# A change to a kernel

A Trainium2 kernel in raw Bass. Each change is traced through the code before it is run; then its result is given, and at the end why.

## The inputs

The reference program's inputs, by name, type and shape:

~~~text
x: float32 [8, 112, 512]
ctx_2048: float32 [8, 375, 512]
itok_BxS_0_1023: int32 [8, 112]
L0_attn_q1_w: float32 [512, 512]
L0_attn_k1_w: float32 [512, 512]
L0_attn_q2_w: float32 [512, 512]
L0_attn_k2_w: float32 [512, 512]
L0_attn_v_w: float32 [512, 512]
L0_attn_o_w: float32 [512, 512]
L0_attn_lambda_param: float32 [16]
L0_xattn_W_kvc: float32 [512, 128]
L0_xattn_W_dq: float32 [512, 192]
L0_xattn_W_uq: float32 [192, 2048]
L0_xattn_W_qr: float32 [192, 1024]
L0_xattn_W_uk: float32 [128, 2048]
L0_xattn_W_kr: float32 [128, 64]
L0_xattn_W_uv: float32 [128, 2048]
L0_xattn_W_o: float32 [2048, 512]
L0_ffn_w_gate: float32 [1408, 512]
L0_ffn_w_up: float32 [1408, 512]
L0_ffn_w_down: float32 [512, 1408]
L0_ffn_up_reorder_index: int32 [512]
L0_ffn_down_reorder_index: int32 [1408]
~~~

## The kernel

This version passes the check below. Parts that the changes do not touch are left out, as marked.

~~~python
from contextlib import ExitStack
import numpy as np
import concourse.bass as bass
from concourse import mybir
ALU = mybir.AluOpType
ACT = mybir.ActivationFunctionType
F32 = mybir.dt.float32
BF16 = mybir.dt.bfloat16
I32 = mybir.dt.int32
U32 = mybir.dt.uint32
AX = mybir.AxisListType
P = 128
B, T, D = 8, 112, 512
DC = D // P
NH, HD = 16, 32
HG = 4
NJ = NH // HG
NPROJ = 5
LK = 375
KTILES, KROWS = 3, 125
KVC, QC, ROPE, XHD = 128, 192, 64, 128
QH = QC // 2
# ... lines 23 to 27 left out
TROWS = LK + 1
# ... lines 29 to 31 left out
FCH = [(0, 512), (512, 512), (1024, 384)]
# ... lines 33 to 45 left out
class Chain:
    def __init__(self, eng, sem):
        self.eng, self.sem, self.base, self.n = eng, sem, 0, 0
# ... lines 49 to 54 left out
    def turned(self, start, steps, per):
        assert self.n == per, (self.n, per)
# ... lines 57 to 126 left out
def build(nc, a, out):
# ... lines 128 to 130 left out
    with top:
        def sem(name):
            return top.enter_context(nc.semaphore(name))
# ... lines 134 to 139 left out
        wdq = keep("wdq", [P, DC, QC])
        wqn = keep("wqn", [QH, 2, NH, XHD])
        gate_w = keep("gate_w", [P, DC, F], BF16)
        up_w = keep("up_w", [P, DC, F], BF16)
# ... lines 144 to 169 left out
        idx_out = sem("idx_out")
        idx_go = sem("idx_go")
        pool_chain = sem("pool_chain")
        count = Chain(nc.gpsimd, pool_chain)
        def fetch(pool, b, half, i):
            pool.tensor_copy(idx_b[half][:], row_idx[:, bass.ds(b * NT, NT)]).then_inc(idx_out, 1)
            pool.wait_ge(idx_out, b + 1)
            pool.sem_inc(idx_go, 1)
            for t in range(NT):
                pool.indirect_dma_start(rows_kv[half][:, t, :], None, table[:],
                                        bass.IndirectOffsetOnAxis(idx_b[half][:, t:t + 1], 0))\
                    .then_inc(rows_in[half], 16)
            pool.wait_ge(rows_in[half], 16 * NT * (i + 1))
            pool.sem_inc(idx_go, 1)
            k = rows_kv[half][:, :, KVC:KW].rearrange("p t (s r) -> p t s r", s=2)
            pool.tensor_tensor(turned[:, :, 0, :], k[:, :, 1, :], sin_q[:, :, 0, :], ALU.mult)
            count(pool.tensor_tensor(turned[:, :, 1, :], k[:, :, 0, :], sin_q[:, :, 1, :], ALU.mult))
            count(pool.tensor_tensor(k, k, cos_q[:], ALU.mult))
            pool.tensor_tensor(k, k, turned[:], ALU.add).then_inc(rows_rot, 1)
        NORM_STEPS = (range(0, B - 1), range(B - 1, B))
        def norm_variance(dve, step):
            bs = NORM_STEPS[step]
            for b in bs:
                last = dve.bn_aggr(mv[:, b, :], stats[:, b, :])
            chain(last)
            chain(dve.tensor_scalar(rstd[:, bs[0]:bs[-1] + 1], mv[:, bs[0]:bs[-1] + 1, 1], EPS, None, ALU.add))
            dve.nop().then_inc(var_set, 1)
        def norm_deviation(act, before, step):
            bs = NORM_STEPS[step]
            act.wait_ge(var_set, before + step + 1)
            act.activation(rstd[:, bs[0]:bs[-1] + 1], rstd[:, bs[0]:bs[-1] + 1], ACT.Sqrt).then_inc(std_set, 1)
        def normalise_x(dve, before, step, done=None):
            bs = NORM_STEPS[step]
            dve.wait_ge(std_set, before + step + 1)
            chain(dve.reciprocal(rstd[:, bs[0]:bs[-1] + 1], rstd[:, bs[0]:bs[-1] + 1]))
            for b in bs:
                last = dve.tensor_scalar(x_all[:, b, :], x_all[:, b, :], mv[:, b, 0:1], rstd[:, b:b + 1],
                                         ALU.subtract, ALU.mult)
                if done is not None:
                    last.then_inc(done, 1)
            if done is None:
                chain(last)
        weights = top.enter_context(ExitStack())
        w_in = weights.enter_context(nc.sbuf_tensor("w_in", [P, NPROJ, DC, D], F32))
        order = weights.enter_context(nc.sbuf_tensor("order", [P, FC], I32))
        order_c = [weights.enter_context(nc.sbuf_tensor(f"order_c{k}", [P, 1], I32)) for k in range(2)]
        EARLY = B // 2
        w_in_sem = sem("w_in_sem")
        w_out_sem = sem("w_out_sem")
        with ExitStack() as st:
            def sb(name, shape, dt=F32):
                return st.enter_context(nc.sbuf_tensor(name, shape, dt))
            def ps(name, shape, dt=F32):
                return st.enter_context(nc.psum_tensor(name, shape, dt))
            ctx_uq = sb("ctx_uq", [P, NH * QC])
            ctx_t = [ctx_uq[:, k * DC * LK:(k + 1) * DC * LK].rearrange("p (c n) -> p c n", c=DC) for k in range(2)]
            wuq_t = ctx_uq[:].rearrange("p (h n) -> p h n", h=NH)
            wuk_t = sb("wuk_t", [P, NH, KVC])
            wkvx = sb("wkvx", [P, DC, 2 * P])
            wkvc_t = sb("wkvc_t", [P, D])
            wkr2 = sb("wkr2", [P, 2 * ROPE])
            rope_k = sb("rope_k", [KROWS, KTILES, 2 * ROPE])
            key_rows = [sb(f"key_rows{k}", [KROWS, KTILES, KW]) for k in range(2)]
            rot = sb("rot", [KROWS, KTILES, 2 * ROPE])
            mean_row = [sb(f"mean_row{k}", [1, KW]) for k in range(2)]
            pieces = Pieces(sb, sem, chain, ident, "", DOWN_LO, (2 * D, F), 3)
            seg_i = sb("seg_i", [T, B * NG], I32)
            seg_k = sb("seg_k", [P, B * NT], I32)
            seg_f = sb("seg_f", [P, B * NT])
            row_c = sb("row_c", [P, 2])
            row_base = sb("row_base", [P, B * NT])
            key_ps = ps("key_ps", [P, 2, 1024])
            join_ps = ps("join_ps", [P, 2, 512])
            mean_ps = join_ps[0:1, 1, 0:KW]
            piece_ps = ps("piece_ps", [P, 2, 512])
            ctx_in = [sem(f"ctx_in{k}") for k in range(2)]
            key_mm = sem("key_mm")
            mean_mm = sem("mean_mm")
            kvc_out = sem("kvc_out")
            rope_out = sem("rope_out")
            mean_out = sem("mean_out")
            table_out = [sem(f"table_out{k}") for k in range(2)]
            wuq_in = sem("wuq_in")
            join_mm = sem("join_mm")
            join_out = sem("join_out")
            ones_set = sem("ones_set")
# ... lines 256 to 261 stand in the diff
                return key_ps[0:KROWS, half, 0:768].rearrange("p (k n) -> p k n", k=KTILES)
            @block.sync
            def _(sp):
                for t_, n_ in ((wkvc_t, "w_kvc_t"), (wkr2, "w_kr2")):
                    sp.dma_start(t_[:], a[n_]).then_inc(weights_in, 16)
                sp.dma_start(wkvx[:, :, 0:P], a["w_kvc"]).then_inc(weights_in, 16)
                sp.dma_start(ctx_t[0], a["ctx_t"][0]).then_inc(ctx_in[0], 16)
                for t_, n_ in ((ident, "ident"), (identb, "identb"), (off_mask, "off_mask"),
                               (rope_k, "rope_k"), (row_c, "row_c"), (row_base, "row_base"),
                               (seg_i, "seg_rows"), (seg_k, "seg_keys")):
                    sp.dma_start(t_[:], a[n_]).then_inc(consts_in, 16)
                sp.dma_start(ctx_t[1], a["ctx_t"][1]).then_inc(ctx_in[1], 16)
                def store_keys(b, half):
                    sp.wait_ge(kvc_out, b + 1)
                    sp.wait_ge(rope_out, b + 1)
                    sp.dma_start(table_rows[b, 0:LK].rearrange("(k p) n -> p k n", k=KTILES),
                                 key_rows[half][:]).then_inc(table_out[half], 16)
                def store_mean(b, half):
                    sp.wait_ge(mean_out, b + 1)
                    sp.dma_start(table_rows[b, LK:TROWS], mean_row[half][:]).then_inc(table_out[half], 16)
                def turn(b, half, first=False):
                    sp.wait_ge(key_mm, b + 1)
                    sp.dma_start(ctx_t[half], a["ctx_t"][b + 2]).then_inc(ctx_in[half], 16)
                    if not first:
                        sp.dma_start(w_in[:, bass.ds(b - 1, 1)], a["w_in"][bass.ds(b - 1, 1)]
                                     .rearrange("m p c n -> p m c n")).then_inc(w_in_sem, 16)
                    store_keys(b, half)
                    if not first:
                        store_mean(b - 1, 1 - half)
                turn(0, 0, True)
                turn(1, 1)
                with sp.Fori(1, B // 2 - 1) as i:
# ... lines 294 to 303 stand in the diff
                sp.dma_start(x_all[:], a["x"].rearrange("b t d -> t b d")).then_inc(x_in, 16)
                sp.dma_start(wdq[:], a["w_dq"]).then_inc(xwq_in, 16)
                for half in range(2):
                    sp.wait_ge(table_out[half], B // 2 * KV_DMAS)
            @block.gpsimd
            def _(pool):
                pool.memset(ones[:], 1.0).then_inc(ones_set, 1)
                pool.dma_start(order[:], a["order"]).then_inc(ord_in, 16)
                pool.wait_ge(ord_in, 16)
                pieces.gather(pool, order, order_c[0], 0, 0, GU, a)
                pool.dma_start(pieces.raw[DOWN][:], a["w_down"][0]).then_inc(pieces.raw_in[DOWN], 16)
                with pool.Fori(1, EARLY) as i:
                    pool.wait_ge(pieces.scaled, 4 * i - 2)
                    pool.sem_inc(pieces.gathers, 1)
                    pieces.gather(pool, order, order_c[0], i, i, GU, a)
                    pool.wait_ge(pieces.scaled, 4 * i)
                    pool.sem_inc(pieces.gathers, 1)
                    pool.dma_start(pieces.raw[DOWN][:], a["w_down"][i]).then_inc(pieces.raw_in[DOWN], 16)
            @block.scalar
            def _(act):
                act.sem_inc(pieces.piece_out, 2)
                act.wait_ge(join_mm, 1)
                act.activation(wkvx[:, :, P:2 * P], join_ps[:, 0, :].rearrange("p (c n) -> p c n", c=DC),
                               ACT.Copy).then_inc(join_out, 1)
                def scale_pair(b, kind):
                    for m, (at, end) in enumerate(COLS[kind]):
                        src = pieces.raw[GU][:, m * D:(m + 1) * D] if kind == GU else pieces.raw[DOWN][:, at:end]
                        pieces.scale(act, 2 * b + m, src, m, m if kind == GU else 2)
                def store_pair(b, i, kind):
                    for m, (at, end) in enumerate(COLS[kind]):
                        cols = bass.ds(i * P, P)
                        if kind == GU:
                            w, s = (gate_w, gate_s) if m == 0 else (up_w, up_s)
                            pieces.store(act, 2 * b + m, D, piece_ps[:, m, :], w[:, :, cols], s[:, cols])
                        else:
                            pieces.store(act, 2 * b + m, end - at, piece_ps[:, m, :],
                                         down_w[:, at // P:end // P, cols], down_s[:, cols] if m == 0 else None)
                def store_mean(b, half):
                    act.wait_ge(mean_mm, b + 1)
                    act.activation(mean_row[half][:], mean_ps, ACT.Copy, scale=1.0 / LK).then_inc(mean_out, 1)
                def turn(b, half, i, peeled=False):
                    scale_pair(b, half)
                    act.wait_ge(key_mm, b + 1)
                    if not peeled:
                        act.wait_ge(table_out[half], i * KV_DMAS)
                    act.activation(key_rows[half][:, :, 0:KVC], keys_of(half)[:, :, 0:KVC],
                                   ACT.Copy).then_inc(kvc_out, 1)
                    if not (peeled and half == 0):
                        store_mean(b - 1, 1 - half)
                        store_pair(b - 1, i - 1 + half, 1 - half)
                turn(0, 0, 0, True)
                turn(1, 1, 0, True)
                with act.Fori(1, B // 2) as i:
                    for half in range(2):
                        turn(2 * i + half, half, i)
                store_mean(B - 1, 1)
                store_pair(B - 1, EARLY - 1, DOWN)
                for k in range(NH // 2):
                    act.wait_ge(join_mm, k + 2)
                    act.activation(wqn[:, :, 2 * k:2 * k + 2, :],
                                   join_ps[0:QH, k % 2, :].rearrange("p (h j n) -> p j h n", h=2, j=2),
                                   ACT.Copy).then_inc(join_out, 1)
            @block.tensor
            def _(pe):
                pe.sem_inc(pieces.piece_mm, 2)
                pe.wait_ge(weights_in, 16 * 3)
                for c in range(DC):
                    mm = pe.matmul(join_ps[:, 0, c * P:(c + 1) * P], wkvc_t[:, c * P:(c + 1) * P], wkr2[:],
                                   start=True, stop=True)
                mm.then_inc(join_mm, 1)
                pe.wait_ge(join_out, 1)
                pe.wait_ge(ones_set, 1)
                def mean(b, half, first=False):
                    pe.wait_ge(kvc_out, b + 1)
                    pe.wait_ge(rope_out, b + 1)
                    if not first:
                        pe.wait_ge(mean_out, b)
                    for k in range(KTILES):
                        mm = pe.matmul(mean_ps, ones[0:KROWS, 0:1], key_rows[half][:, k, :],
                                       start=(k == 0), stop=(k == KTILES - 1))
                    mm.then_inc(mean_mm, 1)
                def turn_pair(b, kind):
                    for m, (at, end) in enumerate(COLS[kind]):
                        pe.wait_ge(pieces.piece_out, 2 * b + m + 1)
                        pieces.transpose(pe, 2 * b + m, end - at, m, piece_ps[:, m, :], identb, ones,
                                         kind == GU or m == 0)
                def turn(b, half, i, first=False):
                    pe.wait_ge(ctx_in[half], 16 * (i + 1))
                    if not (isinstance(b, int) and b < 2):
                        pe.wait_ge(rope_out, b - 1)
                    for k in range(KTILES):
                        for c in range(DC):
                            mm = pe.matmul(key_ps[0:KROWS, half, k * 256:(k + 1) * 256],
                                           ctx_t[half][:, c, k * KROWS:(k + 1) * KROWS], wkvx[:, c, :],
                                           start=(c == 0), stop=(c == DC - 1))
                    mm.then_inc(key_mm, 1)
                    if not first:
                        mean(b - 1, 1 - half, isinstance(b, int) and b == 1)
                        turn_pair(b - 1, 1 - half)
                turn(0, 0, 0, True)
                pe.wait_ge(consts_in, 16 * 8)
                turn(1, 1, 0)
                with pe.Fori(1, B // 2) as i:
                    for half in range(2):
# ... lines 408 to 418 stand in the diff
                            mm = pe.matmul(join_ps[0:QH, k % 2, n * P:(n + 1) * P],
                                           wuq_t[:, 2 * k + h, j * QH:(j + 1) * QH], wuk_t[:, 2 * k + h, :],
                                           start=True, stop=True)
                    mm.then_inc(join_mm, 1)
            @block.vector
            def _(dve):
                dve.sem_inc(pieces.quant, 2)
                def pair(b, kind, count, first=False):
                    raw = pieces.raw[kind]
                    if kind == GU:
                        dve.wait_ge(pieces.raw_in[GU], 32 * count)
                        pieces.inverse(dve, raw[:, 0:D], 0)
                        if not first:
                            pieces.round(dve, 2 * b - 1, F - DOWN_LO, 1)
                        pieces.inverse(dve, raw[:, D:2 * D], 1)
                        pieces.round(dve, 2 * b, D, 0, 0)
                    else:
                        dve.wait_ge(pieces.raw_in[DOWN], 16 * count)
                        pieces.inverse(dve, raw[:], 2, 2)
                        pieces.round(dve, 2 * b - 1, D, 1, 1)
                        pieces.round(dve, 2 * b, DOWN_LO, 0, 2)
                def rotate_keys(b, half, i, peeled=False):
                    if not peeled:
                        dve.wait_ge(table_out[half], i * KV_DMAS)
                    dve.wait_ge(kvc_out, b + 1)
                    chain(dve.tensor_tensor(rot[:], keys_of(half)[:, :, KVC:KVC + 2 * ROPE], rope_k[:], ALU.mult))
                    dve.tensor_tensor(key_rows[half][:, :, KVC:KW], rot[:, :, 0:ROPE], rot[:, :, ROPE:2 * ROPE],
                                      ALU.add).then_inc(rope_out, 1)
                dve.wait_ge(consts_in, 16 * 8)
                pair(0, GU, 1, True)
                rotate_keys(0, 0, 0, True)
                pair(1, DOWN, 1)
                rotate_keys(1, 1, 0, True)
                PER = (3 + 3 + 2 + 2) + (3 + 2 + 2) + 2
                start = chain.value
                with dve.Fori(1, B // 2) as i:
                    chain.turn(start, i - 1, PER)
                    for kind in (GU, DOWN):
                        pair(2 * i + kind, kind, i + 1)
                        rotate_keys(2 * i + kind, kind, i)
                chain.turned(start, B // 2 - 1, PER)
                pieces.round(dve, 2 * B - 1, F - DOWN_LO, 1)
                chain(dve.tensor_copy(seg_f[:], seg_k[:]))
                chain(dve.tensor_scalar(seg_f[:], seg_f[:], row_c[:, 0:1], 0.0, ALU.add, ALU.max))
                chain(dve.tensor_scalar(seg_f[:], seg_f[:], float(LK - 1), row_c[:, 1:2], ALU.min, ALU.mult))
                chain(dve.tensor_tensor(row_idx[:], seg_f[:], row_base[:], ALU.add))
                chain(dve.tensor_copy(seg_rows[:], seg_i[:]))
        with ExitStack() as st:
            def sb(name, shape, dt=F32):
                return st.enter_context(nc.sbuf_tensor(name, shape, dt))
            def ps(name, shape, dt=F32):
                return st.enter_context(nc.psum_tensor(name, shape, dt))
            w_out = sb("w_out", [P, DC, D])
            x_t = [sb(f"x_t{k}", [P, DC, T]) for k in range(2)]
            qk = [[sb(f"qk{m}{k}", [P, NJ, T]) for k in range(2)] for m in range(4)]
            v = [sb(f"v{k}", [T, D]) for k in range(2)]
            prob = [sb(f"prob{k}", [T, HG, 2, T]) for k in range(2)]
            att = [sb(f"att{k}", [T, HG, T]) for k in range(2)]
            att_t = [sb(f"att_t{k}", [T, HG, T]) for k in range(2)]
            o_t = sb("o_t", [P, NJ, T])
            lam = sb("lam", [T, NJ, HG])
            smax = sb("smax", [T, HG, 2])
            ssum = sb("ssum", [T, HG, 2])
            sinv = sb("sinv", [T, HG, 2])
            gu = Pieces(sb, sem, chain, ident, "gu_", D, (2 * D, 2 * D), 2)
            assert EARLY + B - 1 == FC
            proj_ps = ps("proj_ps", [P, 2, 512])
            score_ps = ps("score_ps", [T, HG, 512])
            att_ps = ps("att_ps", [T, 512])
            o_ps = ps("o_ps", [P, 512])
            lam_in = sem("lam_in")
            xt_in = [sem(f"xt_in{k}") for k in range(2)]
            proj_mm = sem("proj_mm")
            proj_out = sem("proj_out")
            score_mm = sem("score_mm")
            score_sub = sem("score_sub")
            prob_exp = sem("prob_exp")
            att_set = sem("att_set")
            att_turn = sem("att_turn")
            att_out = sem("att_out")
# ... lines 499 to 507 left out
            def _(sp):
# ... lines 509 to 514 left out
                with sp.Fori(1, B // 2) as i:
# ... lines 516 to 520 left out
            def _(pool):
                for half in range(2):
                    gu.gather(pool, order, order_c[half], EARLY + half, half, half, a)
                with pool.Fori(1, (B - 2) // 2) as i:
# ... lines 525 to 535 left out
            def _(pe):
                def project(b, half, i, m, bank):
                    if m == 0:
                        pe.wait_ge(xt_in[half], 16 * (i + 1))
                    if m == V:
                        for c in range(DC):
                            mm = pe.matmul(proj_ps[0:T, bank, :], x_t[half][:, c, :], w_in[:, V, c, :],
                                           start=(c == 0), stop=(c == DC - 1))
                    else:
                        for j in range(NJ):
                            for c in range(DC):
                                mm = pe.matmul(proj_ps[:, bank, j * T:(j + 1) * T],
                                               w_in[:, m, c, j * P:(j + 1) * P], x_t[half][:, c, :],
                                               start=(c == 0), stop=(c == DC - 1))
# ... lines 550 to 589 left out
                def batch(b, half, i, first=False, last=False):
                    def ahead(m, bank):
                        if not last:
                            project(b + 1, 1 - half, i + half, m, bank)
                    scores(b, half, 0, first)
                    if not first:
                        turn(b - 1, 2)
                    project(b, half, i, V, 0)
                    if not (first or last):
                        pe.wait_ge(gu.piece_out, 2 * b + 1)
                    ahead(0, 1)
                    if not first:
                        heads_out(b - 1, 1 - half, 2)
                    scores(b, half, 1)
                    if not first:
                        turn(b - 1, 3)
                    pe.wait_ge(proj_out, projected(b, V))
                    ahead(1, 0)
                    if not first:
                        if last:
                            pe.wait_ge(gu.piece_out, 2 * b + 1)
                        else:
                            pe.wait_ge(proj_out, projected(b + 1, 0))
                        piece(2 * b - 1, 1)
                        heads_out(b - 1, 1 - half, 3)
                    scores(b, half, 2)
                    turn(b, 0, first)
                    if not last:
                        pe.wait_ge(proj_out, projected(b + 1, 1))
                    if not first:
                        join_heads(b - 1)
                        if not last:
                            pe.wait_ge(gu.piece_out, 2 * b + 2)
                    ahead(2, 1)
                    heads_out(b, half, 0, first)
                    scores(b, half, 3)
                    turn(b, 1)
                    if not first:
                        pe.wait_ge(y_out, b)
                    ahead(3, 0)
                    if not last:
                        pe.wait_ge(proj_out, projected(b + 1, 2))
                        piece(2 * b, 0)
                    heads_out(b, half, 1)
# ... lines 634 to 642 left out
                with pe.Fori(1, B // 2 - 1) as i:
# ... lines 644 to 652 left out
            def _(act):
# ... lines 654 to 676 left out
                def batch(b, half, first=False, last=False):
                    def ahead(m, bank):
                        if not last:
                            store(b + 1, 1 - half, m, bank)
                    if not first:
                        store_att(b - 1, 2)
                    exp(b, 0)
                    store(b, half, V, 0)
                    ahead(0, 1)
                    if not first:
                        store_att(b - 1, 3)
                    exp(b, 1)
                    if not last:
                        scale_piece(b, half, 0)
                    ahead(1, 0)
                    if not first:
                        store_piece(b - 1, 1, up_w, up_s)
                        store_heads(b - 1)
                    store_att(b, 0)
                    exp(b, 2)
                    ahead(2, 1)
                    store_att(b, 1)
                    exp(b, 3)
                    ahead(3, 0)
                    if not last:
                        scale_piece(b, half, 1)
                        store_piece(b, 0, gate_w, gate_s)
# ... lines 704 to 708 left out
                with act.Fori(1, B // 2 - 1) as i:
# ... lines 710 to 719 left out
            def _(dve):
# ... lines 721 to 744 left out
                def batch(b, half, i, first=False, last=False):
                    shift(b, 0)
                    if not first:
                        combine(b - 1, 3)
                    if not last:
                        inverse(b, half, i, 0)
                    shift(b, 1)
                    combine(b, 0)
                    if not last:
                        gu.round(dve, 2 * b, D, 0, 0)
                    shift(b, 2)
                    combine(b, 1)
                    if not first:
                        add_y(b - 1)
                    if last:
                        norm_variance(dve, 0)
                    else:
                        inverse(b, half, i, 1)
                    shift(b, 3)
                    combine(b, 2)
                    if not last:
                        gu.round(dve, 2 * b + 1, D, 1, 1)
# ... lines 767 to 773 left out
                with dve.Fori(1, B // 2 - 1) as i:
# ... lines 775 to 790 left out
        xq_t = keep("xq_t", [P, B, DC, T], BF16)
        xq_s = keep("xq_s", [T, B])
        with ExitStack() as st:
# ... lines 794 to 797 left out
            wvo = sb("wvo", [P, NH, D])
            wuv_t = sb("wuv_t", [P, NH, KVC])
            wqr = sb("wqr", [QH, 2, NH * ROPE])
            q_all = sb("q_all", [P, 2, T, NH])
            k_t = sb("k_t", [P, 2, NG * GK])
            x_b = sb("x_b", [T, D])
            xb_t = sb("xb_t", [P, DC, T])
# ... lines 805 to 809 left out
            oc_t = sb("oc_t", [P, NG, GQ, NH])
# ... lines 811 to 846 left out
            assert len(START) % RING == 0 and len(TURN) % RING == 0
# ... lines 848 to 858 left out
            def last_user(b, m):
                back, n = 0, m - RING
                while True:
# ... lines 862 to 868 left out
                    else:
                        assert back == 0
# ... lines 871 to 878 left out
            def _(pool):
# ... lines 880 to 884 left out
                with pool.Fori(1, B // 2) as i:
# ... lines 886 to 895 left out
            def _(pe):
# ... lines 897 to 905 left out
                def turn_x(b, m, batch, direct=False):
# ... lines 907 to 910 left out
                    for c in range(DC):
                        mm = pe.transpose(r[:, c * T:(c + 1) * T], x[:, c * P:(c + 1) * P], ident[0:T, 0:T])
                    mm.then_inc(fill, 1)
                def make_qc(b, m):
                    r = bank(b, m)
                    stored(b, m - 1)
                    for j in range(2):
                        for c in range(DC):
                            mm = pe.matmul(r[0:QH, j * T:(j + 1) * T], wdq[:, c, j * QH:(j + 1) * QH], xb_t[:, c, :],
                                           start=(c == 0), stop=(c == DC - 1))
# ... lines 921 to 976 left out
                def join_heads(b):
# ... lines 978 to 980 left out
                    for h in range(NH):
                        mm = pe.matmul(r[0:T, :], oc[:, :, h], wvo[:, h, :], start=(h == 0), stop=(h == NH - 1))
                    mm.then_inc(fill, 1)
                def turn_rounded_x(b, m, batch):
                    r = bank(b, m)
                    pe.wait_ge(xq_set, batch + 1)
                    for c in range(DC):
# ... lines 988 to 1012 left out
                for h in range(NH):
# ... lines 1014 to 1017 left out
                pe.wait_ge(vo_out, NH)
                turn(0, 0)
                turn(1, 1)
                with pe.Fori(1, LOOPED // 2) as i:
# ... lines 1022 to 1034 left out
            def _(act):
# ... lines 1036 to 1041 left out
                def store_x(b, m):
                    store(b, m, xb_t[:], width=DC * T, u=DC)
# ... lines 1044 to 1071 left out
                def store_rounded_x(b, m, batch):
                    act.wait_ge(fill, filled(b, m))
                    src = ring[:, m % RING, :].bitcast(BF16)[:, 0:DC * P].rearrange("p (c t) -> p c t", c=DC)
# ... lines 1075 to 1083 left out
                for h in range(NH):
                    act.wait_ge(vo_mm, h + 1)
                    act.activation(wvo[:, h, :], s_ps[:, (h % 2) * 512:(h % 2 + 1) * 512], ACT.Copy).then_inc(vo_out, 1)
                with act.Fori(0, LOOPED) as b:
# ... lines 1088 to 1111 left out
            def _(dve):
# ... lines 1113 to 1119 left out
                def window(b):
# ... lines 1121 to 1124 left out
                    chain(dve.scalar_tensor_tensor(outside[:], mask[:], float(LK - 1), outside[:], ALU.is_gt, ALU.max))
# ... lines 1126 to 1164 left out
                    chain(magic_add(dve, xy, xmag))
                    magic_sub(dve, xq[:], xy, xmag).then_inc(xq_set, 1)
                chain(dve.tensor_scalar(windowed[:], seg_rows[:], 0.0, None, ALU.is_ge))
                chain(dve.scalar_tensor_tensor(windowed[:], seg_rows[:], float(LK - 1 + SPAN - 1), windowed[:],
                                               ALU.is_le, ALU.mult))
                dve.wait_ge(pads_set, 2)
                window(0)
                rotary_queries(-1, AHEAD0 + 6)
                shift(0)
                window(1)
                normalise(0)
                rotary_queries(-1, AHEAD1 + 7)
                start = chain.value
                PER = 2 + 4 + 2 + 1 + 8 + 2
                with dve.Fori(0, LOOPED) as b:
                    chain.turn(start, b, PER)
                    shift(b + 1)
                    window(b + 2)
                    normalise(b + 1)
                    add_y(b)
                    normalise_and_round(b)
                    rotary_queries(b, QR)
                chain.turned(start, LOOPED, PER)
                shift(B - 1)
                normalise(B - 1)
                add_y(B - 2)
                normalise_and_round(B - 2)
                add_y(B - 1)
                normalise_and_round(B - 1, last=True)
        if STOP == 2:
            dump(nc, x_all, out)
            return
        with ExitStack() as st:
            def sb(name, shape, dt=F32):
                return st.enter_context(nc.sbuf_tensor(name, shape, dt))
            def ps(name, shape, dt=F32):
                return st.enter_context(nc.psum_tensor(name, shape, dt))
            gate = sb("gate", [T, 2, 512])
            upv = sb("upv", [T, 2, 512])
            hid = [sb(f"hid{k}", [T, F]) for k in range(2)]
            hy = sb("hy", [T, F])
            hmag = sb("hmag", [T, F])
            hq = sb("hq", [T, F], BF16)
            hq_t = sb("hq_t", [P, FC, T], BF16)
            ysum = sb("ysum", [T, D])
            xs_b = [sb(f"xs_b{k}", [T, 1]) for k in range(2)]
            hs = [sb(f"hs{k}", [T, 4]) for k in range(2)]
            gu_ps = ps("gu_ps", [T, 2, 2, 512])
            ht_ps = ps("ht_ps", [P, 2048], BF16)
            y3_ps = ps("y3_ps", [T, 512])
            gu_mm = sem("gu_mm")
            gu_out = sem("gu_out")
            gate_set = sem("gate_set")
            silu_out = sem("silu_out")
            hid_go = sem("hid_go")
            hid_set = sem("hid_set")
            hinv_set = sem("hinv_set")
            h_scaled = sem("h_scaled")
            hq_set = sem("hq_set")
            ht_mm = sem("ht_mm")
            ht_out = sem("ht_out")
            y3_mm = sem("y3_mm")
            y3_out = sem("y3_out")
            normed = sem("normed")
            stored = sem("stored")
            NCH = len(FCH)
            block = st.enter_context(nc.Block())
            @block.sync
            def _(sp):
                for b in range(B):
                    sp.wait_ge(normed, b + 1)
                    sp.dma_start(out[b], x_all[:, b, :]).then_inc(stored, 16)
                sp.wait_ge(stored, 16 * B)
            @block.tensor
            def _(pe):
                def gate_up(b, half, n):
                    at, width = FCH[n]
                    pe.wait_ge(gu_out, NCH * b + n + 1)
                    for m, w in enumerate((gate_w, up_w)):
                        for c in range(DC):
# ... lines 1245 to 1257 stand in the diff
                    for c in range(FC):
                        mm = pe.matmul(y3_ps[:], hq_t[:, c, :], down_w[:, c, :], start=(c == 0), stop=(c == FC - 1))
# ... lines 1260 to 1273 stand in the diff
                    g = gate[:, (NCH * half + n) % 2, 0:FCH[n][1]]
                    act.wait_ge(gate_set, NCH * b + n + 1)
                    act.activation(g, g, ACT.Silu).then_inc(silu_out, 1)
                def batch(b, half, last=False):
                    act.wait_ge(hinv_set, b + 1)
                    act.activation(hmag[:], hid[half][:], ACT.Copy, scale=hs[half][:, 3:4])
                    act.activation(hy[:], hid[half][:], ACT.Copy, scale=hs[half][:, 2:3]).then_inc(h_scaled, 1)
                    if not last:
                        for n in range(NCH):
                            silu(b + 1, 1 - half, n)
                    act.wait_ge(ht_mm, b + 1)
                    act.activation(hq_t[:], ht_ps[:, 0:FC * P].rearrange("p (c t) -> p c t", c=FC)[:, :, 0:T],
                                   ACT.Copy).then_inc(ht_out, 1)
                act.sem_inc(h_scaled, 2)
                for n in range(NCH):
                    silu(0, 0, n)
                with act.Fori(0, B // 2 - 1) as i:
                    for half in range(2):
                        batch(2 * i + half, half)
                batch(B - 2, 0)
                batch(B - 1, 1, True)
                norm_deviation(act, 2 + B, 0)
                norm_deviation(act, 2 + B, 1)
            @block.gpsimd
            def _(pool):
                def hidden(b, half, n):
                    at, width = FCH[n]
                    k = (NCH * half + n) % 2
                    if n == 0:
                        pool.wait_ge(h_scaled, b + 1)
                    pool.wait_ge(silu_out, NCH * b + n + 1)
                    pool.wait_ge(gu_out, NCH * b + n + 3)
                    pool.sem_inc(hid_go, 1)
                    pool.tensor_tensor(hid[half][:, at:at + width], gate[:, k, 0:width], upv[:, k, 0:width],
                                       ALU.mult).then_inc(hid_set, 1)
                pool.sem_inc(hid_set, 2)
                with pool.Fori(0, B // 2) as i:
                    for half in range(2):
                        for n in range(NCH):
                            hidden(2 * i + half, half, n)
            @block.vector
            def _(dve):
                def scales(b, half):
                    s, at = hs[half], FCH[-1][0]
                    dve.wait_ge(hid_set, NCH * b + NCH + 1)
                    dve.tensor_reduce(s[:, 0:1], hid[half][:, 0:at], AX.X, ALU.max, apply_absolute_value=True)
                    dve.wait_ge(hid_set, NCH * b + NCH + 2)
                    chain(dve.tensor_reduce(s[:, 1:2], hid[half][:, at:F], AX.X, ALU.max, apply_absolute_value=True))
                    chain(dve.tensor_scalar(s[:, 1:2], s[:, 1:2], s[:, 0:1], 1.0 / FP8_MAX, ALU.max, ALU.mult))
                    chain(dve.reciprocal(s[:, 2:3], s[:, 1:2]))
                    dve.tensor_scalar(s[:, 3:4], s[:, 2:3], 2.0 ** 20, None, ALU.mult).then_inc(hinv_set, 1)
                def round_to(q, y, mag, signal):
                    chain(magic_bits(dve, mag[:].bitcast(U32)))
                    chain(magic_add(dve, y[:], mag[:]))
                    magic_sub(dve, q[:], y[:], mag[:]).then_inc(signal, 1)
                def gated(b, half, n):
                    at, width = FCH[n]
                    k = (NCH * half + n) % 2
                    if n == 0:
                        chain(dve.tensor_copy(xs_b[half][:], xq_s[:, bass.ds(b, 1)]))
                    dve.wait_ge(gu_mm, NCH * b + n + 1)
                    dve.wait_ge(hid_set, NCH * b + n + 1)
                    dve.scalar_tensor_tensor(gate[:, k, 0:width], gu_ps[:, k, 0, 0:width], xs_b[half][:, 0:1],
                                             gate_s[:, at:at + width], ALU.mult, ALU.mult).then_inc(gate_set, 1)
                    dve.scalar_tensor_tensor(upv[:, k, 0:width], gu_ps[:, k, 1, 0:width], xs_b[half][:, 0:1],
                                             up_s[:, at:at + width], ALU.mult, ALU.mult).then_inc(gu_out, 1)
                def add_y(b, half):
                    dve.wait_ge(y3_mm, b + 1)
                    chain(dve.scalar_tensor_tensor(ysum[:], y3_ps[:], hs[half][:, 1:2], down_s[:], ALU.mult, ALU.mult))
                    dve.nop().then_inc(y3_out, 1)
                    x = x_all[:, b, :]
                    chain(dve.tensor_tensor(x, x, ysum[:], ALU.add))
                    chain(dve.bn_stats(stats[:, b, :], x))
                def batch(b, half, first=False, last=False):
                    gated(b, half, 2)
                    scales(b, half)
                    if not last:
                        gated(b + 1, 1 - half, 0)
                        gated(b + 1, 1 - half, 1)
                    if not first:
                        add_y(b - 1, 1 - half)
                    dve.wait_ge(h_scaled, b + 3)
                    round_to(hq, hy, hmag, hq_set)
# ... lines 1357 to 1364 left out
                with dve.Fori(1, B // 2 - 1) as i:
# ... lines 1366 to 1376 left out
def rope_tables():
    half = ROPE // 2
    inv_freq = (np.float32(1.0) / np.float32(10000.0) ** (np.arange(half, dtype=np.float32) / np.float32(half)))
    ang = np.arange(LK, dtype=np.float32)[:, None] * inv_freq.astype(np.float32)
    c, s = np.cos(ang), np.sin(ang)
    return np.concatenate([c, c, -s, s], axis=1).astype(np.float32)
def kernel(x, ctx_2048, itok_BxS_0_1023, L0_attn_q1_w, L0_attn_k1_w, L0_attn_q2_w, L0_attn_k2_w, L0_attn_v_w,
# ... lines 1384 to 1401 left out
    query = np.arange(T) // NH
# ... lines 1403 to 1405 left out
    base = np.arange(B)[None, :] * TROWS + np.where(in_span, 0, LK)[:, None]
    base = np.repeat(np.concatenate([base, base]), NT, axis=1).astype(np.float32)
    groups = seg.reshape(B, NG, GQ)
    seg_rows = np.repeat(groups.transpose(2, 0, 1).reshape(GQ, B * NG), NH, axis=0)
# ... lines 1410 to 1414 left out
    arrays = {
        "x": x,
        "x_t": x.reshape(B, T, DC, P).transpose(0, 3, 2, 1),
# ... lines 1418 to 1421 left out
        "ctx_t": ctx.reshape(B, LK, DC, P).transpose(0, 3, 2, 1),
# ... lines 1423 to 1425 left out
        "w_uq_t": uq.reshape(QC, NH, XHD).transpose(2, 1, 0), "w_uk_t": uk.reshape(KVC, NH, XHD).transpose(2, 1, 0),
        "w_qr": qr.reshape(2, QH, NH * ROPE).transpose(1, 0, 2), "cos_q": cos_q, "sin_q": sin_q,
        "w_uv_t": uv.reshape(KVC, NH, XHD).transpose(2, 1, 0), "w_o": rows(np.asarray(L0_xattn_W_o)),
        "w_gate": np.asarray(L0_ffn_w_gate), "w_up": np.asarray(L0_ffn_w_up),
        "w_down": np.asarray(L0_ffn_w_down).reshape(DC, P, F),
# ... lines 1431 to 1444 left out
~~~

## The check

Each version is built for the chip and then run in the instruction-level simulator with its race detector on. The run must end, and the outputs must be finite and agree with the reference within bounds. A version can fail by a data race, a semaphore race, a deadlock, NaN or inf, wrong values, a read of memory that it has not written, or a refusal by the build. The simulator fills memory that was never written with NaN and refuses most reads of bytes that still belong to an earlier tile.

## Change 1, to the kernel above

~~~diff
--- before.py
+++ after.py
@@ -256,6 +256,8 @@
             ord_in = sem("ord_in")
             block = st.enter_context(nc.Block())
             KV_DMAS = 2 * 16
+            UQ_FIRST = 6
+            assert UQ_FIRST * QC <= DC * LK
             GU, DOWN = 0, 1
             COLS = (((0, D), (0, D)), DOWN_COLS)
             def keys_of(half):
@@ -294,10 +296,12 @@
                     for half in range(2):
                         turn(2 * i + half, half)
                 sp.dma_start(wuk_t[:], a["w_uk_t"]).then_inc(wuq_in, 16)
+                sp.wait_ge(key_mm, B - 1)
+                sp.dma_start(wuq_t[:, 0:UQ_FIRST], a["w_uq_t"][:, 0:UQ_FIRST]).then_inc(wuq_in, 16)
                 store_keys(B - 2, 0)
                 store_mean(B - 3, 1)
                 sp.wait_ge(key_mm, B)
-                sp.dma_start(wuq_t, a["w_uq_t"]).then_inc(wuq_in, 16)
+                sp.dma_start(wuq_t[:, UQ_FIRST:NH], a["w_uq_t"][:, UQ_FIRST:NH]).then_inc(wuq_in, 16)
                 store_mean(B - 2, 0)
                 store_keys(B - 1, 1)
                 store_mean(B - 1, 1)
@@ -408,11 +412,13 @@
                         turn(2 * i + half, half, i)
                 mean(B - 1, 1)
                 turn_pair(B - 1, DOWN)
-                pe.wait_ge(wuq_in, 32)
+                pe.wait_ge(wuq_in, 2 * 16)
                 pe.wait_ge(mean_out, B)
                 for k in range(NH // 2):
                     if k > 0:
                         pe.wait_ge(join_out, k)
+                    if k == UQ_FIRST // 2:
+                        pe.wait_ge(wuq_in, 3 * 16)
                     for h in range(2):
                         for j in range(2):
                             n = 2 * h + j
@@ -1245,13 +1251,12 @@
                             mm = pe.matmul(gu_ps[:, (NCH * half + n) % 2, m, 0:width], xq_t[:, b, c, :],
                                            w[:, c, at:at + width], start=(c == 0), stop=(c == DC - 1))
                     mm.then_inc(gu_mm, 1)
-                def batch(b, half, ahead=True):
+                def batch(b, half, ahead=NCH):
                     pe.wait_ge(hq_set, b + 1)
                     for c in range(FC):
                         mm = pe.transpose(ht_ps[:, c * P:c * P + T], hq[:, c * P:(c + 1) * P], identb[0:T, 0:T])
                     mm.then_inc(ht_mm, 1)
                     if ahead:
-                        gate_up(b + 2, half, 0)
                         gate_up(b + 2, half, 1)
                     pe.wait_ge(ht_out, b + 1)
                     pe.wait_ge(y3_out, b + 1)
@@ -1260,14 +1265,17 @@
                     mm.then_inc(y3_mm, 1)
                     if ahead:
                         gate_up(b + 2, half, 2)
-                for b in range(2):
-                    for n in range(NCH):
-                        gate_up(b, b, n)
-                with pe.Fori(0, B // 2 - 1) as i:
+                    if ahead == NCH:
+                        gate_up(b + 3, 1 - half, 0)
+                for b, n in ((0, 0), (0, 1), (0, 2), (1, 0), (1, 1), (1, 2), (2, 0)):
+                    gate_up(b, b % 2, n)
+                with pe.Fori(0, B // 2 - 2) as i:
                     for half in range(2):
                         batch(2 * i + half, half)
-                batch(B - 2, 0, False)
-                batch(B - 1, 1, False)
+                batch(B - 4, 0)
+                batch(B - 3, 1, NCH - 1)
+                batch(B - 2, 0, 0)
+                batch(B - 1, 1, 0)
             @block.scalar
             def _(act):
                 def silu(b, half, n):
~~~

### Trace

1. Hunks in order.
 - Hunk 1: adds `UQ_FIRST = 6` and an assert on `UQ_FIRST * QC <= DC * LK`.
 - Hunk 2 (sync): splits the load of `wuq_t` in two. Heads 0 to 5 go after `key_mm >= B - 1`, heads 6 to 15 after `key_mm >= B`. Both raise `wuq_in` by 16.
 - Hunk 3 (tensor): waits `wuq_in >= 32` before the join loop and `>= 48` at k = 3.
 - Hunk 4 (tensor, last phase): `ahead` becomes a count, and `gate_up(b + 2, half, 0)` leaves its place before the ht_out wait. Touches `gu_ps`, `gu_out`, `gu_mm`.
 - Hunk 5: adds `gate_up(b + 3, 1 - half, 0)` at the end of a batch, a longer prologue, a loop shorter by one trip and four peeled batches.

2. Hunk 1, bytes. `ctx_uq` is NH*QC = 3072 elements wide. `ctx_t[0]` holds 0 to 1499 and `ctx_t[1]` holds 1500 to 2999. Heads 0 to 5 hold 6*192 = 1152 elements, inside `ctx_t[0]`. The assert is 1152 <= 1500, true. Heads 6 to 15 hold 1152 to 3071, over the tail of `ctx_t[0]` and all of `ctx_t[1]`.

3. Does the early write hit `ctx_t[0]` while matmuls still read it? `turn(b, half, i)` raises `key_mm` once on its last matmul, so 7 is reached by b = 6, half 0, the last user of `ctx_t[0]`. Matmuls complete in program order, so 7 covers all its readers. The last load into `ctx_t[0]` is batch 6, issued at the sync turn of b = 4, and the PE waited for it through `ctx_in[0]`. The second part waits for `key_mm >= 8`, which covers `ctx_t[1]`. The overwrite is ordered.

4. Can the earlier `sp.wait_ge(key_mm, B - 1)` block sync against the PE? The seventh PE turn needs `ctx_in[0]` for batch 6 and `rope_out >= 5`. Keys of batch 4 need `table_out[0] >= 64`, that is the keys and means of batches 0 and 2. The sync turns (b = 0 to 5) have stored those, mean 2 in the turn of b = 3. The PE also passes batch 5, whose ACT step needs `table_out[1] >= 64`; mean 3 is stored in the turn of b = 4. Nothing needs `store_keys(B - 2, 0)` first, so no cycle.

5. Hunk 3, what does `wuq_in >= 32` mean now? Three DMAs raise it:
 - `sp.dma_start(wuk_t[:], a["w_uk_t"])`
 - `wuq_t[:, 0:UQ_FIRST]` after `key_mm >= 7`
 - `wuq_t[:, UQ_FIRST:NH]` after `key_mm >= 8`
Before the change there were two increments of 16 and a wait for 32, the total, so only full completion of both met it. Now the total is 48 and 32 is an intermediate value.

6. Is the third DMA held back until the first two have landed, or until the PE has passed the 32 wait? Between the second and third issue, sync runs `store_keys(B - 2, 0)` (waits `kvc_out`, `rope_out`), `store_mean(B - 3, 1)` (waits `mean_out`) and `sp.wait_ge(key_mm, B)`. None of these waits on `wuq_in`, and none is raised by the PE after its 32 wait. `key_mm = 8` comes from the PE's `turn(7)`, before `mean(B - 1, 1)`, `turn_pair(B - 1, DOWN)` and the 32 wait. So when the PE reaches the wait, the third DMA may already be in flight.

7. Does queue order on sync save it? The Trainium skill's page on DMA says completion is not FIFO per issuing engine: each DMA is spread over up to 16 engines, each posting its own +1. It says two DMAs in flight on one semaphore can let a wait for the earlier one pass on the later one's counts. One mixed count: wuk_t 16, first part 10, last part 6 gives 32. The wait passes with six engines' shares of heads 0 to 5 still outstanding. Time between issues makes this unlikely but does not order it. The increments of parts one and two are interchangeable to this wait, with no line that separates them.

8. Consequence: at k = 0 to 2 the matmuls read `wuq_t[:, 2 * k + h, ...]`, heads 0 to 5, possibly still holding context. The wait for 48 at k = 3 is the full total and is sound for heads 6 to 15, but comes after those reads. `wuk_t` is likewise only covered by the same mixed count.

9. For comparison, do printed waits elsewhere accept partial totals with later DMAs outstanding? `weights_in` 48 and `consts_in` 128 are totals of the DMAs listed. `ctx_in` and `table_out` are one per half, and the next load of a half comes after the PE's `key_mm`, which follows that half's wait. So those counts cannot be mixed. `wuq_in` is the new exception.

10. Hunks 4 and 5, order. Number items g = 3b + n. The prologue runs g = 0 to 6. Batch b then runs 3b+7, 3b+8, 3b+9: b = 0 gives 7, 8, 9 and b = 1 gives 10, 11, 12. The loop covers b = 0 to 3, up to 18. `batch(4, 0)` gives 19 to 21, `batch(5, 1, 2)` gives 22 and 23, and the last two give none. All 24 items appear once, in order. The bank slot is g % 2, and `half` for b + 3 is `1 - half`, as its parity requires.

11. Could the moved item stall? Its wait `gu_out >= g + 1` stands for item g - 2 being consumed, given a starting credit of 2 implied by GpSimd's `NCH * b + n + 3` (the line that sets it is left out). Before batch b, item 3b+6 waits for `gated(b + 1, .., 1)`. The vector engine runs that before its `hq_set` of batch b, which the PE would wait for next anyway. Item 3b+4, its input, is issued in batch b - 1 before y3, and `add_y(b - 1)` comes after that gated call on the vector side. For b = 0, item 6 waits on `gated(1, 1, 1)`, whose inputs are items 0 to 4 and the prologue silus. No cycle.

12. Ranking. The FFN reorder closes, and the overwrite of `ctx_uq` closes on `key_mm`. What remains is the 32 wait on `wuq_in`, which increments of either of two unordered DMAs can meet. That is met first as a semaphore race; the unordered read of `wuq_t` follows from it. The forecast is failure by semaphore race.

Verdict before the run: it fails with a semaphore race (chance of passing: 7 in 100).

### Result

The version failed with a semaphore race.

~~~text
SemaphoreRace: PE (I-576) waits for semaphore $134 wuq_in >= 32, which can be met by SP (I-157) (incremented it to 16), SP (I-159) (incremented it to 32) and also by SP (I-159) (incremented it to 32), SP (I-166) (incremented it to 48): on hardware the wait may pass after either.
~~~

## Trying a fix

Steps 5 to 8 found it: PE (I-576) waits `wuq_in >= 32`; SP (I-157), SP (I-159) and SP (I-166) load `wuk_t` and heads 0 to 5 and 6 to 15. I-166 is unordered against that wait, so its load needs a separate count.

~~~diff
--- before.py
+++ after.py
@@ -251,4 +251,5 @@
             table_out = [sem(f"table_out{k}") for k in range(2)]
             wuq_in = sem("wuq_in")
+            wuq_rest_in = sem("wuq_rest_in")
             join_mm = sem("join_mm")
             join_out = sem("join_out")
@@ -302,5 +303,5 @@
                 store_mean(B - 3, 1)
                 sp.wait_ge(key_mm, B)
-                sp.dma_start(wuq_t[:, UQ_FIRST:NH], a["w_uq_t"][:, UQ_FIRST:NH]).then_inc(wuq_in, 16)
+                sp.dma_start(wuq_t[:, UQ_FIRST:NH], a["w_uq_t"][:, UQ_FIRST:NH]).then_inc(wuq_rest_in, 16)
                 store_mean(B - 2, 0)
                 store_keys(B - 1, 1)
@@ -419,5 +420,5 @@
                         pe.wait_ge(join_out, k)
                     if k == UQ_FIRST // 2:
-                        pe.wait_ge(wuq_in, 3 * 16)
+                        pe.wait_ge(wuq_rest_in, 16)
                     for h in range(2):
                         for j in range(2):
~~~

Only the loads of `wuk_t` and heads 0 to 5 now raise `wuq_in`, so 32 is its total and needs both complete. Heads 6 to 15 have their own count, waited for at k = 3 before their first read. The split and the early load stay. One more semaphore is taken. A fault hidden in the `gate_up` reorder is possible, but its waits close when recounted, so a pass is likely. Chance of passing: 91 in 100.

The patched version passed the check.

The pass confirms that `wuq_in >= 32` is again a total and that no second fault appears in this run; the patched version was not run on a chip. The patch cures the fault: heads 6 to 15 get their own count and no ordering wait is added. A separate count was not strictly needed, as the try put it: a wait on sync for `wuq_in >= 32` before the third load would also have ordered its increments after the counted ones, at the price of holding that load back. It gives up no overlap, only one more semaphore. The `gate_up` reorder passed along with it, but no run tested it alone, and the forecast's recount of its waits rests on a starting credit in a left-out line.

## Why change 1 failed

The rule comes from the Trainium skill's DMA page: each DMA posts its completions engine by engine, so two DMAs in flight on one semaphore can meet a wait for the first while its data is incomplete. Before the change, 32 was the total of two DMAs, so nothing could stand in for either. A chip could compute wrong values: the joins at k = 0 to 2 may read old context bytes, or `wuk_t` before all of it has landed. This was not run on a chip.

The trace in hindsight. The forecast was right. Steps 5 to 7 decided it. The reason given in step 9 is partly false; its conclusion holds. There the `key_mm` reason covers `ctx_in` only; the next `table_out` store of keys follows `kvc_out` and `rope_out`, which ACT and the vector engine raise after their own `table_out` waits. Step 11 rested on a left-out starting credit and said so; the patched version keeps that reorder and passed, which settles the stall doubt for the simulator only.

To carry over. When one DMA on a shared semaphore is split in two, recount the total and check that every increment an earlier wait does not count is ordered after that wait or after the increments it counts. Where it is not, add such an order or give the later part its own semaphore.
